# A change to a kernel

A Trainium2 kernel in raw Bass. Each change is traced through the code before it is run; then its result is given, and at the end why.

## The inputs

The reference program's inputs, by name, type and shape:

~~~text
L0_attn_a_x: float32 [2, 1024, 512]
L0_attn_a_w_in: float32 [2560, 512]
L0_attn_a_w_out: float32 [512, 512]
L0_attn_b_Wq1: float32 [512, 512]
L0_attn_b_Wq2: float32 [512, 512]
L0_attn_b_Wk: float32 [512, 512]
L0_attn_b_Wv: float32 [512, 512]
L0_attn_b_Wlam: float32 [512, 16]
L0_attn_b_Wo: float32 [512, 512]
L0_ffn_w_gate_up: float32 [4096, 512]
L0_ffn_w_proj: float32 [512, 2048]
~~~

## The kernel

This version passes the check below. Parts that the changes do not touch are left out, as marked.

~~~python
from contextlib import ExitStack
import concourse.bass as bass
from concourse import mybir
F32 = mybir.dt.float32
F32R = mybir.dt.float32r
BF16 = mybir.dt.bfloat16
F16 = mybir.dt.float16
ALU = mybir.AluOpType
ACT = mybir.ActivationFunctionType
AX = mybir.AxisListType
ds = bass.ds
P = 128
D = 512
NB, S = 2, 1024
NT = NB * S
BLK = 512
NBLK = NT // BLK
TPB = BLK // P
KT = D // P
HEADS, HD = 16, 32
CH = 64
NCH = BLK // CH
HID = 4 * D
MT = HID // P
GROUP = 64
LN_EPS = 1e-5
RMS_EPS = 1.1920928955078125e-07
UP = 1024.0
class Steps:
    def __init__(self, eng, sem, per=0, before=0, turn=0):
        self.eng, self.sem, self.per, self.before, self.turn, self.k = eng, sem, per, before, turn, 0
    def did(self, ins):
        ins.then_inc(self.sem, 1)
        self.k += 1
        return ins
    def value(self):
        return self.before + self.turn * self.per + self.k
    def settle(self):
        self.eng.wait_ge(self.sem, self.value())
class Norm:
    def __init__(self, nc, ctx, tag, core, rows=None):
        sem = lambda n: ctx.enter_context(nc.semaphore(f"{tag}_{n}"))
        sb = lambda n, w, dt=F32: ctx.enter_context(nc.sbuf_tensor(f"{tag}_{n}", [P, w], dt))
        self.core = core
        self.stats_seen = sem("stats_seen")
        self.var_ready, self.root_ready = sem("var_ready"), sem("root_ready")
        self.rows_ready, self.turned, self.high_stored, self.stored = (
            sem("rows_ready"), sem("turned"), sem("high_stored"), sem("stored"))
        self.stats, self.mv = sb("stats", TPB * 6), sb("mv", TPB * 2)
        self.var, self.root, self.inv = sb("var", TPB), sb("root", TPB), sb("inv", TPB)
        self.rows = rows or [sb(f"rows{i}", D) for i in range(2)]
    def dve(self, v, blk, turn, split):
# ... lines 53 to 68 left out
        for t in range(TPB):
            if t >= 2:
                eng.wait_ge(self.turned, turn * TPB + t - 1)
            eng.tensor_scalar(self.rows[t % 2][:, :], x[:, ds(blk * (TPB * D) + t * D, D)],
                              self.mv[:, 2 * t:2 * t + 1], self.inv[:, t:t + 1],
                              ALU.subtract, ALU.mult).then_inc(self.rows_ready, 1)
        if split:
            for t in range(TPB):
                eng.wait_ge(self.high_stored, turn * TPB + t + 1)
                eng.tensor_tensor(self.half(blk, 1, t), self.bank(t), self.half(blk, 0, t),
                                  ALU.subtract).then_inc(self.stored, 1)
    def half(self, blk, which, t):
        h = self.core["hT16"]
        return h[:, ds(blk * (2 * KT * BLK) + which * KT * BLK, KT * BLK)].rearrange(
            "p (k t) -> p k t", k=KT)[:, :, t * P:(t + 1) * P]
    def bank(self, t):
        return self.core["norm_banks"][t % 2][:, :].rearrange("p (k t) -> p k t", k=KT)
    def act(self, eng, blk, turn, split):
        eng.wait_ge(self.var_ready, turn + 1)
        eng.activation(self.root[:, :], self.var[:, :], ACT.Sqrt).then_inc(self.root_ready, 1)
        for t in range(TPB):
            eng.wait_ge(self.turned, turn * TPB + t + 1)
            if split:
                eng.activation(self.half(blk, 0, t), self.bank(t), ACT.Copy).then_inc(self.high_stored, 1)
            else:
                h = self.core["hT"][:, ds(blk * (KT * BLK), KT * BLK)].rearrange(
                    "p (k t) -> p k t", k=KT)[:, :, t * P:(t + 1) * P]
                eng.activation(h, self.bank(t), ACT.Copy).then_inc(self.stored, 1)
    def pe(self, eng, turn):
        for t in range(TPB):
            eng.wait_ge(self.rows_ready, turn * TPB + t + 1)
            if t >= 2:
                eng.wait_ge(self.stored, turn * TPB + t - 1)
            for k in range(KT):
                last = eng.transpose(self.bank(t)[:, k, :], self.rows[t % 2][:, k * P:(k + 1) * P],
                                     self.core["ident"][:, :])
            last.then_inc(self.turned, 1)
def phase_start(nc, core, x_in):
    with ExitStack() as ctx:
        sem = lambda n: ctx.enter_context(nc.semaphore(n))
# ... lines 109 to 113 left out
        def _(sp):
            for i in range(NBLK):
                sp.dma_start(core["x"][:, i * TPB * D:(i + 1) * TPB * D].rearrange("p (t d) -> p t d", t=TPB),
                             x_in[i * BLK:(i + 1) * BLK, :].rearrange("(t p) d -> p t d", p=P)
                             ).then_inc(loaded[i], 16)
        @block.gpsimd
        def _(pool):
            pool.memset(core["ident"][:, :], 0.0).then_inc(zeroed, 1)
            pool.memset(core["ones"][:, :], 1.0).then_inc(ones_ready, 1)
            pool.memset(core["headones"][:, :], 0.0).then_inc(zeroed, 1)
            pool.memset(core["groupones"][:, :], 0.0).then_inc(zeroed, 1)
            pool.wait_ge(zeroed, 3)
            pool.affine_select(out=core["ident"][:, :], in_=core["ident"][:, :], compare_op=ALU.not_equal,
                               fill=1.0, base=0, pattern=[[-1, P]], channel_multiplier=1).then_inc(const_ready, 1)
# ... lines 128 to 148 left out
        def _(act):
            for i in range(NBLK):
                norm.act(act, i, i, False)
        @block.tensor
        def _(pe):
            pe.wait_ge(const_ready, 1)
            for i in range(NBLK):
                if i:
                    pe.wait_ge(norm.stored, i * TPB)
                norm.pe(pe, i)
COL = {n: i * D for i, n in enumerate(("q", "k", "v", "a", "g"))}
PROJ = ("k", "v", "a", "q", "g")
def phase_gated(nc, core, w_inT, w_outT, w_guT, w_pT):
    with ExitStack() as ctx:
        sem = lambda n: ctx.enter_context(nc.semaphore("a_" + n))
        sb = lambda n, w, dt=F32: ctx.enter_context(nc.sbuf_tensor("a_" + n, [P, w], dt))
# ... lines 165 to 180 left out
        w_loaded, wo_loaded = {n: sem("w_loaded_" + n) for n in PROJ}, sem("wo_loaded")
        piece_loaded = sem("piece_loaded")
        proj_done, evac, rms_summed, rms_root, tile_used = (
            sem("proj_done"), sem("evac"), sem("rms_summed"), sem("rms_root"), sem("tile_used"))
# ... lines 185 to 190 left out
        bank = core["banks"]
        NQ = 3
        QB = KT * NQ
        block = ctx.enter_context(nc.Block())
        W = core["W"]
        @block.sync
        def _(sp):
            for n in PROJ:
                sp.dma_start(win[:, :].rearrange("p (k n) -> p k n", k=KT)[:, :, COL[n]:COL[n] + D],
                             w_inT.rearrange("(k p) n -> p k n", p=P)[:, :, COL[n]:COL[n] + D]
                             ).then_inc(w_loaded[n], 16)
            sp.dma_start(wout[:, :].rearrange("p (k n) -> p k n", k=KT),
                         w_outT.rearrange("(k p) n -> p k n", p=P)).then_inc(wo_loaded, 16)
            with sp.Fori(0, NBLK) as i:
                for c in range(KT):
                    for j in range(NQ):
# ... lines 207 to 210 left out
                        else:
                            src = w_pT[ds(i * (KT * P) + c * P, P), :]
                        sp.dma_start(stage[:, :], src).then_inc(piece_loaded, 16)
        @block.tensor
        def _(pe):
            def output(i):
                pe.wait_ge(wo_loaded, 16)
                pe.wait_ge(y_ready, i * KT + KT)
                for t in range(TPB):
                    if t >= 2:
                        pe.wait_ge(out_added, i * TPB + t - 1)
                    for k in range(KT):
                        last = pe.matmul(bank[6 + t % 2][:, :], yT[:, k * BLK + t * P:k * BLK + (t + 1) * P],
                                         wout[:, k * D:(k + 1) * D], start=(k == 0), stop=(k == KT - 1))
                    last.then_inc(out_done, 1)
            def project(i, first):
                for c in range(KT):
                    for j, name in enumerate(PROJ):
                        n = 5 * c + j
                        if first and c == 0:
                            pe.wait_ge(w_loaded[name], 16)
                        back = n - 4
                        pe.wait_ge(evac, i * (6 * KT) + 4 + (
                            6 * (back // 5) + back % 5 + (1 if back % 5 < 3 else 2)))
                        for k in range(KT):
                            last = pe.matmul(bank[n % 4][:, :],
                                             win[:, k * 5 * D + COL[name] + c * P:k * 5 * D + COL[name] + (c + 1) * P],
                                             core["hT"][:, ds(i * (KT * BLK) + k * BLK, BLK)],
                                             start=(k == 0), stop=(k == KT - 1))
                        last.then_inc(proj_done, 1)
                        if 1 <= j <= NQ:
                            m = c * NQ + j - 1
                            pe.wait_ge(w_abs, i * QB + m + 1)
                            pe.wait_ge(scaled, i * QB + m + 1)
                            pe.matmul(bank[5][:, :], core["groupones"][:, :], wabs[m % 2][:, :], start=True,
                                      stop=True).then_inc(group_summed, 1)
                        if j == 1 and c == 1 and not first:
                            norm.pe(pe, i - 1)
                        if j == 4:
                            pe.wait_ge(evac, i * (6 * KT) + 4 + 6 * c + 5)
                            pe.wait_ge(rms_root, i * KT + c + 1)
                            pe.matmul(bank[4][:, :], core["headones"][:, :], qq[:, :], start=True,
                                      stop=True).then_inc(rms_summed, 1)
                    if c == 0 and not first:
                        output(i - 1)
# ... lines 256 to 262 left out
        def _(act):
# ... lines 264 to 266 left out
            def piece(i, n):
                act.wait_ge(piece_loaded, i * (16 * QB) + 16 * n + 16)
                act.wait_ge(made, i * QB + n + 1)
                act.activation(wb[n % 2][:, :], stage[:, :], ACT.Copy).then_inc(w_cast, 1)
                act.wait_ge(w_cast, i * QB + n + 2)
                act.activation(wabs[n % 2][:, :], wb[n % 2][:, :], ACT.Abs).then_inc(w_abs, 1)
                act.activation(sign[n % 2][:, :], wb[n % 2][:, :], ACT.Sign).then_inc(w_sign, 1)
            def turn(i, first):
                for c in range(KT):
                    def take(j):
                        act.wait_ge(proj_done, i * (5 * KT) + 5 * c + j + 1)
                        return bank[(5 * c + j) % 4][:, :]
                    piece(i, c * NQ)
                    src = take(0)
                    act.wait_ge(k_used, i * KT + c + 1)
                    act.activation(k_sb[:, :], src, ACT.Tanh).then_inc(evac, 1)
                    src = take(1)
                    act.wait_ge(tile_used, i * KT + c + 1)
                    act.activation(v_sb[c % 2][:, :], src, ACT.Copy).then_inc(evac, 1)
                    if c == 1 and not first:
                        norm.act(act, i - 1, i - 1, True)
                    piece(i, c * NQ + 1)
                    src = take(2)
                    act.wait_ge(a_used, i * KT + c + 1)
                    act.activation(a_sb[:, :], src, ACT.Sigmoid, bias=core["two"][:, 0:1]).then_inc(evac, 1)
                    src = take(3)
                    act.wait_ge(qq_used, i * KT + c + 1)
                    act.activation(q_sb[:, :], src, ACT.Copy).then_inc(evac, 1)
                    act.activation(qq[:, :], src, ACT.Square).then_inc(evac, 1)
                    piece(i, c * NQ + 2)
                    src = take(4)
                    act.activation(g_sb[c % 2][:, :], src, ACT.Sigmoid).then_inc(evac, 1)
                    act.wait_ge(rms_summed, i * KT + c + 1)
                    act.activation(root[:, :], bank[4][:, :], ACT.Sqrt, bias=core["eps"][:, 0:1],
                                   scale=1.0 / HD).then_inc(rms_root, 1)
            turn(0, True)
            with act.Fori(1, NBLK) as i:
# ... lines 304 to 306 left out
        def _(pool):
            pool.sem_inc(made, 2)
            with pool.Fori(0, NBLK) as i:
                p = Steps(pool, gp, per=3 * QB, turn=i)
                for c in range(KT):
                    for j in range(NQ):
# ... lines 313 to 324 left out
                        else:
                            dst = W[:, ds(i * (KT * D) + (KT * 2 * HID + c * D), D)]
                        pool.tensor_tensor(dst, wb[n % 2][:, :], s, ALU.add).then_inc(made, 1)
                assert p.k == p.per
        @block.vector
# ... lines 330 to 341 left out
            def finish(v, i):
                for t in range(TPB):
                    dve.wait_ge(out_done, i * TPB + t + 1)
                    xt = core["x"][:, ds(i * (TPB * D) + t * D, D)]
                    v.did(dve.tensor_tensor(xt, xt, bank[6 + t % 2][:, :], ALU.add))
                    v.settle()
                    dve.sem_inc(out_added, 1)
            def turn(v, i, first):
                did, settle = v.did, v.settle
                def quantise(n):
                    b = n % 2
                    dve.wait_ge(group_summed, i * QB + n + 1)
                    dve.wait_ge(made, i * QB + n + 1)
                    dve.tensor_scalar(sc[b][:, :], bank[5][:, :], 1.0 / GROUP, 1e-8, ALU.mult,
                                      ALU.max).then_inc(scaled, 1)
                    dve.wait_ge(scaled, i * QB + n + 2)
                    dve.scalar_tensor_tensor(hit[b][:, :], sc[b][:, :], 257.0 / 512, wabs[b][:, :],
                                             ALU.mult, ALU.is_lt).then_inc(hits, 1)
# ... lines 360 to 432 left out
def phase_ffn(nc, core, tag, out):
    with ExitStack() as ctx:
        sem = lambda n: ctx.enter_context(nc.semaphore(f"{tag}_{n}"))
        sb = lambda n, w, dt=F32: ctx.enter_context(nc.sbuf_tensor(f"{tag}_{n}", [P, w], dt))
        h = sb("h", MT * BLK)
        hi, lo = sb("hi", MT * BLK, F16), sb("lo", MT * BLK, F16)
# ... lines 439 to 443 left out
        summed, rooted, scaled, high, low = sem("summed"), sem("rooted"), sem("scaled"), sem("high"), sem("low")
# ... lines 445 to 449 left out
        bank = core["banks"]
# ... lines 451 to 453 left out
        def _(pe):
# ... lines 455 to 457 left out
            def normalise(j):
                if norm:
                    pe.wait_ge(added, j * TPB + 2 * TPB)
                    norm.pe(pe, j)
            def normalised(j):
                if norm:
                    pe.wait_ge(norm.stored, j * TPB + TPB)
            def up(i, before=None):
                for m in range(MT):
# ... lines 467 to 472 left out
                    for dst, col in ((g, m * P), (u, HID + m * P)):
                        for k in range(KT):
                            for half in range(2):
                                last = pe.matmul(dst[:, :], W[:, k * 2 * HID + col:k * 2 * HID + col + P],
                                                 hT[:, ds(i * (2 * KT * BLK) + (half * KT + k) * BLK, BLK)],
                                                 start=(k + half == 0), stop=(k == KT - 1 and half == 1))
                    last.then_inc(made_up, 1)
                    if m == 1 and before is not None:
                        normalise(before)
                if before is not None:
                    normalised(before)
            def sum_squares(i):
                pe.wait_ge(sq_added, i * MT + MT)
                pe.wait_ge(hidden, i * MT + MT + 2)
                pe.matmul(bank[2][:, :], core["ones"][:, :], acc[:, :], start=True, stop=True).then_inc(summed, 1)
            def finish(j, following=None):
                if out is not None:
                    pe.wait_ge(down_loaded, 16)
                for m in range(MT):
                    pe.wait_ge(high, j * MT + m + 1)
                    pe.wait_ge(low, j * MT + m + 1)
                    for t in range(TPB):
                        if m == 0:
# ... lines 496 to 500 left out
                        if m == MT - 1:
                            last.then_inc(down, 1)
                    if m < MT - 1:
                        last.then_inc(halves_read, 1)
                    if m == 1 and following is not None:
                        sum_squares(following)
# ... lines 507 to 517 left out
        def square(act, i, m):
            act.wait_ge(hidden, i * MT + m + 3)
            act.wait_ge(sq_added, i * MT + m - 1) if m >= 2 else None
            act.activation(sq[m % 2][:, :], h[:, m * BLK:(m + 1) * BLK], ACT.Square).then_inc(squared, 1)
        @block.scalar
        def _(act):
            act.sem_inc(rooted, 1)
            def turn(i, first):
# ... lines 526 to 536 left out
                for m in range(MT):
# ... lines 538 to 542 left out
                    act.activation(hi[:, m * BLK:(m + 1) * BLK], h[:, m * BLK:(m + 1) * BLK],
                                   ACT.Copy).then_inc(high, 1)
                if norm and not first:
                    norm.act(act, i - 1, i - 1, False)
# ... lines 547 to 552 left out
        def _(dve):
            dve.sem_inc(added, TPB)
            def finish(v, j):
                for t in range(TPB):
                    dve.wait_ge(down, j * TPB + TPB + t + 1)
                    xt = core["x"][:, ds(j * (TPB * D) + t * D, D)]
                    v.did(dve.scalar_tensor_tensor(xt, bank[4 + t][:, :], 1.0 / UP, xt, ALU.mult, ALU.add))
                    v.settle()
                    dve.sem_inc(added, 1)
                if norm:
                    norm.dve(v, j, j, False)
            def hidden_units(v, i):
                def add_square(m):
                    dve.wait_ge(squared, i * MT + m + 1)
                    if m == 0:
                        dve.tensor_copy(acc[:, :], sq[0][:, :]).then_inc(sq_added, 1)
                    else:
                        dve.wait_ge(sq_added, i * MT + m)
                        dve.tensor_tensor(acc[:, :], acc[:, :], sq[m % 2][:, :], ALU.add).then_inc(sq_added, 1)
# ... lines 572 to 581 left out
                for m in range(MT + 1):
# ... lines 583 to 585 left out
                    if m:
                        a, b = (m - 1) * BLK, m * BLK
                        dve.wait_ge(high, i * MT + m)
                        dve.tensor_tensor(lo[:, a:b], h[:, a:b], hi[:, a:b], ALU.subtract).then_inc(low, 1)
            v = Steps(dve, vec)
            hidden_units(v, 0)
# ... lines 592 to 603 left out
            def _(sp):
                sp.dma_start(core["W_dram"], W[:, :]).then_inc(stored, 16)
                sp.wait_ge(stored, 16)
        else:
            @block.sync
            def _(sp):
                for q in range(4):
                    for part in range(2):
                        cols = slice(part * HID + q * D, part * HID + (q + 1) * D)
                        sp.dma_start(gu[:, :, cols], gu_dram[:, :, cols]).then_inc(quarter_loaded[q], 16)
                sp.dma_start(W[:, KT * 2 * HID:], core["W_dram"][:, KT * 2 * HID:]).then_inc(down_loaded, 16)
                with sp.Fori(0, NBLK) as i:
                    sp.wait_ge(added, i * TPB + 2 * TPB)
                    sp.dma_start(out[ds(i * BLK, BLK), :].rearrange("(t p) d -> p t d", p=P),
                                 core["x"][:, ds(i * (TPB * D), TPB * D)].rearrange("p (t d) -> p t d", t=TPB)
                                 ).then_inc(stored, 16)
                sp.wait_ge(stored, 16 * NBLK)
CQ = S // BLK
QT = S // P
HPT = P // HD
HT = HEADS // HPT
SCALE = 1.0 / HD ** 0.5
STEPS = [(c, kt) for c in range(CQ) for kt in range(TPB * (c + 1))]
ROWS = [(pair, qt, kc) for qt in range(QT) for kc in range(qt // TPB + 1) for pair in range(HPT // 2)]
NS, NR = len(STEPS), len(ROWS)
TILES = NS * HPT
CHUNK_END = [HPT * sum(1 for s in STEPS if s[0] <= c) for c in range(CQ)]
def phase_attention(nc, core, wq1, wq2, wk, wv, wlam, wo):
    with ExitStack() as ctx:
        sem = lambda n: ctx.enter_context(nc.semaphore("b_" + n))
        sb = lambda n, w, dt=F32: ctx.enter_context(nc.sbuf_tensor("b_" + n, [P, w], dt))
        wsl = [sb(f"wsl{i}", KT * P) for i in range(4)]
        lam_all, lam_w, wo_sl = sb("lam_all", KT * HEADS), sb("lam_w", KT * P), sb("wo_sl", D)
        high = [sb(f"high{i}", S, F32R) for i in range(2)]
        low = [sb(f"low{i}", S, F32R) for i in range(2)]
        stack = sb("stack", 3 * HPT * S, F32R)
        vT = [sb(f"vT{i}", BLK) for i in range(CQ)]
        v_rows, lamT, yT = sb("v_rows", S), sb("lamT", S), sb("yT", S)
        prob = [sb(f"prob{i}", BLK) for i in range(2 * HPT)]
        bias = [sb(f"bias{i}", S, BF16) for i in range(2)]
        ones_b, select = sb("ones_b", P, BF16), sb("select", QT)
        maxima = sb("maxima", HPT * QT * CQ)
        rounded, neg2 = sb("rounded", HPT * QT, BF16), sb("neg2", P)
        negT = [sb(f"negT{i}", P, BF16) for i in range(2)]
        ident_b, later_key, mask = sb("ident_b", P, BF16), sb("later_key", P, BF16), sb("mask", P)
        rden, part = sb("rden", BLK), sb("part", BLK)
        w_loaded = [sem(f"w_loaded{i}") for i in range(4)]
        lam_loaded, wo_loaded = sem("lam_loaded"), sem("wo_loaded")
        staged = [sem(f"staged{i}") for i in range(3)]
        lam_w_ready, proj_done, high_done, low_done, vl_done = (
            sem("lam_w_ready"), sem("proj_done"), sem("high_done"), sem("low_done"), sem("vl_done"))
        v_turned, v_ready, row_done, row_max = sem("v_turned"), sem("v_ready"), sem("row_done"), sem("row_max")
        neg_ready, neg_turned, negT_ready, bias_ready = (
            sem("neg_ready"), sem("neg_turned"), sem("negT_ready"), sem("bias_ready"))
        scored, exped, weighed = sem("scored"), sem("exped"), sem("weighed")
        y_taken, y_ready, out_done, out_added = sem("y_taken"), sem("y_ready"), sem("out_done"), sem("out_added")
        vec, nvec, const_ready, pconst = sem("s_vec"), sem("s_nvec"), sem("const_ready"), sem("pconst")
        norm = Norm(nc, ctx, "n2", core, rows=[rden, part])
        bank, x, hT = core["banks"], core["x"], core["hT"]
        block = ctx.enter_context(nc.Block())
        ORDER = ("k", "q1", "v", "lam", "q2")
        PROJS = len(ORDER) * CQ
        def stacked(which, hh, lo, hi):
            at = (which * HPT + hh) * S
            return stack[:, at + lo:at + hi]
        W_AT = {"k": 0, "q1": 1, "v": 2, "q2": 3}
        def kv_head(w, hh):
            return w * (HPT // 2) + hh // 2
        def row_bank(w, n):
            return n % 4 * 2 if w == 0 else 6
        @block.sync
        def _(sp):
            sp.dma_start(lam_all[:, :].rearrange("p (k n) -> p k n", k=KT),
                         wlam.rearrange("(k p) n -> p k n", p=P)).then_inc(lam_loaded, 16)
            with sp.Fori(0, NB) as b:
                with sp.Fori(0, HT) as h:
                    r = sp.snap(b * HT + h)
                    def weights(n, w):
                        sp.dma_start(wsl[n][:, :].rearrange("p (k n) -> p k n", k=KT),
                                     w.rearrange("(k p) n -> p k n", p=P)[:, :, ds(h * P, P)]
                                     ).then_inc(w_loaded[n], 16)
                    for n, w in enumerate((wk, wq1, wv, wq2)):
                        weights(n, w)
                    for which in range(3):
                        sp.wait_ge(low_done, r * 3 * CQ + (which + 1) * CQ)
                        for quarter in range(4):
                            is_low = quarter % 2 if which == 0 else quarter // 2
                            src = (low if is_low else high)[which % 2]
                            for hh in range(HPT):
                                sp.dma_start(
                                    stacked(which, hh, 0, S)[quarter * HD:(quarter + 1) * HD, :].bitcast(F32),
                                    src[hh * HD:(hh + 1) * HD, :].bitcast(F32)).then_inc(staged[which], 16)
                    sp.wait_ge(out_done, r * QT + 1)
                    sp.dma_start(wo_sl[:, :], wo[ds(h * P, P), :]).then_inc(wo_loaded, 16)
        @block.tensor
        def _(pe):
            pe.sem_inc(out_done, 1)
            with pe.Fori(0, NB) as b:
                with pe.Fori(0, HT) as h:
                    r = pe.snap(b * HT + h)
                    R, T = pe.snap(r * (2 * NR)), pe.snap(r * (2 * TILES))
                    for u in range(PROJS):
                        name, c = ORDER[u // CQ], u % CQ
                        if u == 0:
                            pe.wait_ge(out_added, r * QT + 1)
                        if 4 <= u < 8:
                            pe.wait_ge(low_done, r * 3 * CQ + u - 3)
                        if u >= 8:
                            pe.wait_ge(vl_done, r * 4 + u - 7)
                        if c == 0:
                            if name != "lam":
                                pe.wait_ge(w_loaded[W_AT[name]], r * 16 + 16)
                            else:
                                pe.wait_ge(lam_w_ready, r + 1)
                        w = wsl[W_AT[name]] if name != "lam" else lam_w
                        for k in range(KT):
                            last = pe.matmul(bank[u % 4], w[:, k * P:(k + 1) * P],
                                             hT[:, ds(b * (CQ * KT * BLK) + (c * KT + k) * BLK, BLK)],
                                             start=(k == 0), stop=(k == KT - 1))
                        last.then_inc(proj_done, 1)
                    for c in range(CQ):
                        pe.wait_ge(vl_done, r * 4 + c + 1)
                        for t in range(TPB):
                            last = pe.transpose(bank[6 + c][:, t * P:(t + 1) * P],
                                                vT[c][:, t * P:(t + 1) * P], core["ident"][:, :])
                        last.then_inc(v_turned, 1)
                    def row(w, n):
                        pair, qt, kc = ROWS[n]
                        at = row_bank(w, n)
                        if w == 0 and n < 4:
                            pe.wait_ge(v_ready, r * CQ + CQ)
                            pe.wait_ge(low_done, (r + 1) * 3 * CQ)
                        else:
                            pe.wait_ge(row_max, R + (n - 3 if w == 0 else NR + n))
                        hi = min((kc + 1) * BLK, (qt + 1) * P)
                        width, diagonal = hi - kc * BLK, kc == qt // TPB
                        for j in range(2):
                            hh = 2 * pair + j
                            last = pe.matmul(bank[at + j][:, 0:width], stacked(1 + w, hh, qt * P, (qt + 1) * P),
                                             stacked(0, kv_head(w, hh), kc * BLK, hi), start=True, stop=not diagonal)
                            if diagonal:
                                last = pe.matmul(bank[at + j][:, width - P:width], later_key[:, :], ident_b[:, :],
                                                 start=False, stop=True)
                        last.then_inc(row_done, 1)
                    def turn_maxima(w):
                        pe.wait_ge(neg_ready, r * 2 + w + 1)
                        pe.transpose(bank[6][:, 0:P], neg2[:, :], core["ident"][:, :]).then_inc(neg_turned, 1)
                    def scores(w, s):
                        c, kt = STEPS[s]
                        off = max(kt * P - c * BLK, 0)
                        for hh in range(HPT):
                            g = (w * NS + s) * HPT + hh
                            if g >= HPT:
                                pe.wait_ge(exped, T + g - HPT + 1)
                            pe.matmul(bank[hh][:, off:BLK], stacked(0, kv_head(w, hh), kt * P, (kt + 1) * P),
                                      stacked(1 + w, hh, c * BLK + off, (c + 1) * BLK), start=True, stop=False)
                        if kt == 0:
                            pe.wait_ge(bias_ready, r * (2 * CQ) + w * CQ + c + 1)
                        for hh in range(HPT):
                            rows = slice(hh * HD, (hh + 1) * HD)
                            last = pe.matmul(bank[hh][:, off:BLK], ones_b[rows, :],
                                             bias[w][rows, c * BLK + off:(c + 1) * BLK],
                                             start=False, stop=kt < TPB * c)
                            if kt < TPB * c:
                                last.then_inc(scored, 1)
                        if kt >= TPB * c:
                            for hh in range(HPT):
                                pe.matmul(bank[hh][:, off:off + P], ident_b[:, :], later_key[:, :],
                                          start=False, stop=True).then_inc(scored, 1)
                    def weigh(w, s, between=lambda: None):
                        c, kt = STEPS[s]
                        off = max(kt * P - c * BLK, 0)
                        first, final = kt == 0, kt == TPB * (c + 1) - 1
                        if first and w * CQ + c:
                            pe.wait_ge(y_taken, r * (2 * CQ) + w * CQ + c)
                        g = (w * NS + s) * HPT
                        for hh in range(HPT):
                            pe.wait_ge(exped, T + g + hh + 1)
                            pe.matmul(bank[4][hh * HD:(hh + 1) * HD, off:BLK],
                                      v_rows[:, kt * P + kv_head(w, hh) * HD:kt * P + (kv_head(w, hh) + 1) * HD],
                                      prob[(g + hh) % (2 * HPT)][:, off:BLK], start=first, stop=final)
                        between()
                        for hh in range(HPT):
                            pe.matmul(bank[5][hh * HD:(hh + 1) * HD, off:BLK], core["ones"][:, 0:HD],
                                      prob[(g + hh) % (2 * HPT)][:, off:BLK], start=first,
                                      stop=final).then_inc(weighed, 1)
                    for which in range(2):
                        pe.wait_ge(staged[which], (r + 1) * 256)
                    pe.wait_ge(const_ready, 1)
                    for n in range(NR):
                        row(0, n)
                    turn_maxima(0)
                    pe.wait_ge(staged[2], (r + 1) * 256)
                    pe.wait_ge(negT_ready, r * 2 + 1)
                    for s in range(NS):
                        scores(0, s)
                        row(1, 2 * s)
                        if s:
                            weigh(0, s - 1, lambda: row(1, 2 * s + 1))
                        else:
                            row(1, 1)
                    weigh(0, NS - 1)
# ... lines 806 to 813 left out
                    for t in range(QT):
                        if t >= 4:
                            pe.wait_ge(out_added, r * QT + t - 2)
                        pe.matmul(bank[t % 4][:, :], yT[:, t * P:(t + 1) * P], wo_sl[:, :],
                                  start=True, stop=True).then_inc(out_done, 1)
                for j in range(CQ):
                    norm.pe(pe, b * CQ + j)
                    pe.wait_ge(norm.stored, (b * CQ + j) * TPB + TPB)
        @block.scalar
        def _(act):
            with act.Fori(0, NB) as b:
                with act.Fori(0, HT) as h:
                    r = act.snap(b * HT + h)
                    T = act.snap(r * (2 * TILES))
                    def high_half(which, c):
                        u = (which if which < 2 else 4) * CQ + c
                        act.wait_ge(proj_done, r * PROJS + u + 1)
                        if which == 2:
                            act.wait_ge(staged[0], (r + 1) * 256)
                        act.activation(high[which % 2][:, c * BLK:(c + 1) * BLK], bank[u % 4],
                                       ACT.Copy).then_inc(high_done, 1)
                    for which in range(2):
                        for c in range(CQ):
                            high_half(which, c)
                    for c in range(CQ):
                        act.wait_ge(proj_done, r * PROJS + 2 * CQ + c + 1)
                        act.activation(vT[c][:, :], bank[c], ACT.Copy).then_inc(vl_done, 1)
                    for c in range(CQ):
                        act.wait_ge(proj_done, r * PROJS + 3 * CQ + c + 1)
                        act.activation(lamT[:, c * BLK:(c + 1) * BLK], bank[2 + c], ACT.Sigmoid).then_inc(vl_done, 1)
                    for c in range(CQ):
                        high_half(2, c)
                    for c in range(CQ):
                        act.wait_ge(v_turned, r * CQ + c + 1)
                        act.activation(v_rows[:, c * BLK:(c + 1) * BLK], bank[6 + c][:, :],
                                       ACT.Copy).then_inc(v_ready, 1)
                    def maxima_out(w):
                        act.wait_ge(neg_turned, r * 2 + w + 1)
                        act.activation(negT[w][:, :], bank[6][:, 0:P], ACT.Copy).then_inc(negT_ready, 1)
                    for w in range(2):
                        maxima_out(w)
                        for s, (c, kt) in enumerate(STEPS):
                            off = max(kt * P - c * BLK, 0)
                            for hh in range(HPT):
                                g = (w * NS + s) * HPT + hh
                                act.wait_ge(scored, T + g + 1)
                                if g >= 2 * HPT:
                                    act.wait_ge(weighed, T + g - 2 * HPT + 1)
                                act.activation(prob[g % (2 * HPT)][:, off:BLK], bank[hh][:, off:BLK], ACT.Exp,
                                               scale=SCALE).then_inc(exped, 1)
                for j in range(CQ):
                    norm.act(act, b * CQ + j, b * CQ + j, True)
        @block.gpsimd
        def _(pool):
# ... lines 868 to 871 left out
            with pool.Fori(0, NB) as b:
                with pool.Fori(0, HT) as h:
                    r = pool.snap(b * HT + h)
                    T = pool.snap(r * (2 * TILES))
# ... lines 876 to 884 left out
        def _(dve):
# ... lines 886 to 899 left out
            with dve.Fori(0, NB) as b:
                with dve.Fori(0, HT) as h:
                    r = dve.snap(b * HT + h)
                    R, T = dve.snap(r * (2 * NR)), dve.snap(r * (2 * TILES))
                    v = Steps(dve, vec, per=per, before=pre, turn=r)
                    for k in range(KT):
                        last = dve.tensor_copy(
                            lam_w[:, k * P:(k + 1) * P].rearrange("p (h d) -> p h d", h=HPT),
                            lam_all[:, ds(h * HPT + k * HEADS, HPT)].unsqueeze(2).to_broadcast([P, HPT, HD]))
                    last.then_inc(lam_w_ready, 1)
                    for n in range(3 * CQ):
                        which, c = n // CQ, n % CQ
                        u = (which if which < 2 else 4) * CQ + c
                        dve.wait_ge(high_done, r * 3 * CQ + n + 1)
                        dve.tensor_tensor(low[which % 2][:, c * BLK:(c + 1) * BLK], bank[u % 4],
                                          high[which % 2][:, c * BLK:(c + 1) * BLK].bitcast(F32),
                                          ALU.subtract).then_inc(low_done, 1)
                    def row(w, n):
                        pair, qt, kc = ROWS[n]
                        width = min(BLK, (qt + 1) * P - kc * BLK)
                        at = row_bank(w, n)
                        dve.wait_ge(row_done, R + w * NR + n + 1)
                        dve.tensor_reduce(
                            maxima[:, :].rearrange("p (h q c) -> p h q c", h=HPT, q=QT)[:, 2 * pair:2 * pair + 2, qt, kc],
                            core["psum"][:, at * BLK:(at + 2) * BLK].rearrange("p (h k) -> p h k", h=2)[:, :, 0:width],
                            AX.X, ALU.max).then_inc(row_max, 1)
                    def negate(w):
# ... lines 927 to 931 left out
                        v.did(dve.tensor_reduce(part_of[:, 0], maxima[:, :].rearrange(
                            "p (h q c) -> p h q c", h=HPT, q=QT), AX.X, ALU.max, negate=True))
                        v.settle()
                        for n in range(2):
# ... lines 936 to 981 left out
def build(nc, x, w_inT, w_outT, wq1, wq2, wk, wv, wlam, wo, w_guT, w_pT, out, upto=4):
    nc.disable_value_cache = True
    with ExitStack() as ctx:
        sb = lambda n, w, dt=F32: ctx.enter_context(nc.sbuf_tensor(n, [P, w], dt))
        core = {
            "x": sb("x", NT // P * D), "hT": sb("hT", KT * NT),
            "ident": sb("ident", P), "ones": sb("ones", P), "headones": sb("headones", P),
            "groupones": sb("groupones", P, BF16),
            "two": sb("two", 1), "eps": sb("eps", 1), "eps_up": sb("eps_up", 1), "keep": sb("keep", NBLK),
        }
        core["hT16"] = core["hT"][:, :].bitcast(F16)
        core["psum"] = ctx.enter_context(nc.psum_tensor("psum", [P, 8 * BLK], F32))
# ... lines 994 to 997 left out
        core["W_dram"] = nc.dram_tensor("ternary", wide, BF16).ap()
        if upto >= 1:
            with nc.sbuf_tensor("W", wide, BF16) as core["W"]:
# ... lines 1001 to 1005 left out
        if upto >= 4:
            with nc.sbuf_tensor("W2", wide, BF16) as core["W"]:
                phase_ffn(nc, core, "f2", out)
        else:
            with nc.semaphore("dbg") as s, nc.Block() as block:
                @block.sync
                def _(sp):
                    sp.dma_start(out[:, :].rearrange("(t p) d -> p t d", p=P),
                                 core["x"][:, :].rearrange("p (t d) -> p t d", t=NT // P)).then_inc(s, 16)
                    sp.wait_ge(s, 16)
# ... lines 1016 to 1028 left out
def kernel(**inputs):
# ... lines 1030 to 1035 left out
    args = [nc.dram_tensor(n, v.shape, _mybir.dt.from_np(v.dtype), kind="ExternalInput").ap()
            for n, v in arrays.items()]
    out = nc.dram_tensor("out", (NT, D), F32, kind="ExternalOutput").ap()
# ... lines 1039 to 1042 left out
~~~

## The check

Each version is built for the chip and then run in the instruction-level simulator with its race detector on. The run must end, and the outputs must be finite and agree with the reference within bounds. A version can fail by a data race, a semaphore race, a deadlock, NaN or inf, wrong values, a read of memory that it has not written, or a refusal by the build. The simulator fills memory that was never written with NaN and refuses most reads of bytes that still belong to an earlier tile.

## Change 1, to the kernel above

~~~diff
--- before.py
+++ after.py
@@ -634,9 +634,8 @@
         sb = lambda n, w, dt=F32: ctx.enter_context(nc.sbuf_tensor("b_" + n, [P, w], dt))
         wsl = [sb(f"wsl{i}", KT * P) for i in range(4)]
         lam_all, lam_w, wo_sl = sb("lam_all", KT * HEADS), sb("lam_w", KT * P), sb("wo_sl", D)
-        high = [sb(f"high{i}", S, F32R) for i in range(2)]
-        low = [sb(f"low{i}", S, F32R) for i in range(2)]
-        stack = sb("stack", 3 * HPT * S, F32R)
+        kT = [sb(f"kT{w}", S) for w in range(2)]
+        qT = [sb(f"qT{w}", S) for w in range(2)]
         vT = [sb(f"vT{i}", BLK) for i in range(CQ)]
         v_rows, lamT, yT = sb("v_rows", S), sb("lamT", S), sb("yT", S)
         prob = [sb(f"prob{i}", BLK) for i in range(2 * HPT)]
@@ -649,9 +648,8 @@
         rden, part = sb("rden", BLK), sb("part", BLK)
         w_loaded = [sem(f"w_loaded{i}") for i in range(4)]
         lam_loaded, wo_loaded = sem("lam_loaded"), sem("wo_loaded")
-        staged = [sem(f"staged{i}") for i in range(3)]
-        lam_w_ready, proj_done, high_done, low_done, vl_done = (
-            sem("lam_w_ready"), sem("proj_done"), sem("high_done"), sem("low_done"), sem("vl_done"))
+        lam_w_ready, proj_done, vl_done = sem("lam_w_ready"), sem("proj_done"), sem("vl_done")
+        k_ready, q_ready = [sem(f"k_ready{w}") for w in range(2)], sem("q_ready")
         v_turned, v_ready, row_done, row_max = sem("v_turned"), sem("v_ready"), sem("row_done"), sem("row_max")
         neg_ready, neg_turned, negT_ready, bias_ready = (
             sem("neg_ready"), sem("neg_turned"), sem("negT_ready"), sem("bias_ready"))
@@ -663,12 +661,12 @@
         block = ctx.enter_context(nc.Block())
         ORDER = ("k", "q1", "v", "lam", "q2")
         PROJS = len(ORDER) * CQ
-        def stacked(which, hh, lo, hi):
-            at = (which * HPT + hh) * S
-            return stack[:, at + lo:at + hi]
         W_AT = {"k": 0, "q1": 1, "v": 2, "q2": 3}
-        def kv_head(w, hh):
-            return w * (HPT // 2) + hh // 2
+        HEAD_AT = [0, 2, 1, 3]
+        def kv_head(w, j):
+            return w * (HPT // 2) + j % 2
+        def strip(tile, j, lo, hi):
+            return tile[j * HD:(j + 1) * HD, lo:hi]
         def row_bank(w, n):
             return n % 4 * 2 if w == 0 else 6
         @block.sync
@@ -679,20 +677,17 @@
                 with sp.Fori(0, HT) as h:
                     r = sp.snap(b * HT + h)
                     def weights(n, w):
-                        sp.dma_start(wsl[n][:, :].rearrange("p (k n) -> p k n", k=KT),
-                                     w.rearrange("(k p) n -> p k n", p=P)[:, :, ds(h * P, P)]
-                                     ).then_inc(w_loaded[n], 16)
+                        dst = wsl[n][:, :].rearrange("p (k n) -> p k n", k=KT)
+                        src = w.rearrange("(k p) n -> p k n", p=P)[:, :, ds(h * P, P)]
+                        if n in (W_AT["q1"], W_AT["q2"]):
+                            for hh in range(HPT):
+                                sp.dma_start(dst[:, :, hh * HD:(hh + 1) * HD],
+                                             src[:, :, HEAD_AT[hh] * HD:(HEAD_AT[hh] + 1) * HD]
+                                             ).then_inc(w_loaded[n], 16)
+                        else:
+                            sp.dma_start(dst, src).then_inc(w_loaded[n], 16)
                     for n, w in enumerate((wk, wq1, wv, wq2)):
                         weights(n, w)
-                    for which in range(3):
-                        sp.wait_ge(low_done, r * 3 * CQ + (which + 1) * CQ)
-                        for quarter in range(4):
-                            is_low = quarter % 2 if which == 0 else quarter // 2
-                            src = (low if is_low else high)[which % 2]
-                            for hh in range(HPT):
-                                sp.dma_start(
-                                    stacked(which, hh, 0, S)[quarter * HD:(quarter + 1) * HD, :].bitcast(F32),
-                                    src[hh * HD:(hh + 1) * HD, :].bitcast(F32)).then_inc(staged[which], 16)
                     sp.wait_ge(out_done, r * QT + 1)
                     sp.dma_start(wo_sl[:, :], wo[ds(h * P, P), :]).then_inc(wo_loaded, 16)
         @block.tensor
@@ -706,18 +701,23 @@
                         name, c = ORDER[u // CQ], u % CQ
                         if u == 0:
                             pe.wait_ge(out_added, r * QT + 1)
-                        if 4 <= u < 8:
-                            pe.wait_ge(low_done, r * 3 * CQ + u - 3)
+                        if 4 <= u < 6:
+                            for w in range(2):
+                                pe.wait_ge(k_ready[w], r * CQ + u - 3)
+                        if 6 <= u < 8:
+                            pe.wait_ge(q_ready, r * (2 * CQ) + u - 5)
                         if u >= 8:
                             pe.wait_ge(vl_done, r * 4 + u - 7)
                         if c == 0:
                             if name != "lam":
-                                pe.wait_ge(w_loaded[W_AT[name]], r * 16 + 16)
+                                full = 16 * (HPT if name in ("q1", "q2") else 1)
+                                pe.wait_ge(w_loaded[W_AT[name]], r * full + full)
                             else:
                                 pe.wait_ge(lam_w_ready, r + 1)
                         w = wsl[W_AT[name]] if name != "lam" else lam_w
                         for k in range(KT):
-                            last = pe.matmul(bank[u % 4], w[:, k * P:(k + 1) * P],
+                            lhs = w[:, k * P:(k + 1) * P]
+                            last = pe.matmul(bank[u % 4], lhs,
                                              hT[:, ds(b * (CQ * KT * BLK) + (c * KT + k) * BLK, BLK)],
                                              start=(k == 0), stop=(k == KT - 1))
                         last.then_inc(proj_done, 1)
@@ -732,16 +732,17 @@
                         at = row_bank(w, n)
                         if w == 0 and n < 4:
                             pe.wait_ge(v_ready, r * CQ + CQ)
-                            pe.wait_ge(low_done, (r + 1) * 3 * CQ)
+                            pe.wait_ge(k_ready[1], r * CQ + CQ)
                         else:
                             pe.wait_ge(row_max, R + (n - 3 if w == 0 else NR + n))
                         hi = min((kc + 1) * BLK, (qt + 1) * P)
                         width, diagonal = hi - kc * BLK, kc == qt // TPB
                         for j in range(2):
                             hh = 2 * pair + j
-                            last = pe.matmul(bank[at + j][:, 0:width], stacked(1 + w, hh, qt * P, (qt + 1) * P),
-                                             stacked(0, kv_head(w, hh), kc * BLK, hi), start=True, stop=not diagonal)
-                            if diagonal:
+                            last = pe.matmul(bank[at + j][:, 0:width], strip(qT[w], hh, qt * P, (qt + 1) * P),
+                                             strip(kT[w], hh, kc * BLK, hi), start=True, stop=not diagonal)
+                        if diagonal:
+                            for j in range(2):
                                 last = pe.matmul(bank[at + j][:, width - P:width], later_key[:, :], ident_b[:, :],
                                                  start=False, stop=True)
                         last.then_inc(row_done, 1)
@@ -755,8 +756,9 @@
                             g = (w * NS + s) * HPT + hh
                             if g >= HPT:
                                 pe.wait_ge(exped, T + g - HPT + 1)
-                            pe.matmul(bank[hh][:, off:BLK], stacked(0, kv_head(w, hh), kt * P, (kt + 1) * P),
-                                      stacked(1 + w, hh, c * BLK + off, (c + 1) * BLK), start=True, stop=False)
+                        for hh in range(HPT):
+                            pe.matmul(bank[hh][:, off:BLK], strip(kT[w], hh, kt * P, (kt + 1) * P),
+                                      strip(qT[w], hh, c * BLK + off, (c + 1) * BLK), start=True, stop=False)
                         if kt == 0:
                             pe.wait_ge(bias_ready, r * (2 * CQ) + w * CQ + c + 1)
                         for hh in range(HPT):
@@ -779,21 +781,18 @@
                         g = (w * NS + s) * HPT
                         for hh in range(HPT):
                             pe.wait_ge(exped, T + g + hh + 1)
-                            pe.matmul(bank[4][hh * HD:(hh + 1) * HD, off:BLK],
+                            pe.matmul(bank[4][HEAD_AT[hh] * HD:(HEAD_AT[hh] + 1) * HD, off:BLK],
                                       v_rows[:, kt * P + kv_head(w, hh) * HD:kt * P + (kv_head(w, hh) + 1) * HD],
                                       prob[(g + hh) % (2 * HPT)][:, off:BLK], start=first, stop=final)
                         between()
                         for hh in range(HPT):
-                            pe.matmul(bank[5][hh * HD:(hh + 1) * HD, off:BLK], core["ones"][:, 0:HD],
+                            pe.matmul(bank[5][HEAD_AT[hh] * HD:(HEAD_AT[hh] + 1) * HD, off:BLK], core["ones"][:, 0:HD],
                                       prob[(g + hh) % (2 * HPT)][:, off:BLK], start=first,
                                       stop=final).then_inc(weighed, 1)
-                    for which in range(2):
-                        pe.wait_ge(staged[which], (r + 1) * 256)
                     pe.wait_ge(const_ready, 1)
                     for n in range(NR):
                         row(0, n)
                     turn_maxima(0)
-                    pe.wait_ge(staged[2], (r + 1) * 256)
                     pe.wait_ge(negT_ready, r * 2 + 1)
                     for s in range(NS):
                         scores(0, s)
@@ -825,16 +824,17 @@
                 with act.Fori(0, HT) as h:
                     r = act.snap(b * HT + h)
                     T = act.snap(r * (2 * TILES))
-                    def high_half(which, c):
-                        u = (which if which < 2 else 4) * CQ + c
+                    def query(w, c):
+                        u = (4 if w else 1) * CQ + c
                         act.wait_ge(proj_done, r * PROJS + u + 1)
-                        if which == 2:
-                            act.wait_ge(staged[0], (r + 1) * 256)
-                        act.activation(high[which % 2][:, c * BLK:(c + 1) * BLK], bank[u % 4],
-                                       ACT.Copy).then_inc(high_done, 1)
-                    for which in range(2):
-                        for c in range(CQ):
-                            high_half(which, c)
+                        act.activation(qT[w][:, c * BLK:(c + 1) * BLK], bank[u % 4], ACT.Copy).then_inc(q_ready, 1)
+                    for c in range(CQ):
+                        act.wait_ge(proj_done, r * PROJS + c + 1)
+                        act.activation(kT[0][0:P // 2, c * BLK:(c + 1) * BLK], bank[c][0:P // 2, :], ACT.Copy)
+                        act.activation(kT[0][P // 2:P, c * BLK:(c + 1) * BLK], bank[c][0:P // 2, :],
+                                       ACT.Copy).then_inc(k_ready[0], 1)
+                    for c in range(CQ):
+                        query(0, c)
                     for c in range(CQ):
                         act.wait_ge(proj_done, r * PROJS + 2 * CQ + c + 1)
                         act.activation(vT[c][:, :], bank[c], ACT.Copy).then_inc(vl_done, 1)
@@ -842,7 +842,7 @@
                         act.wait_ge(proj_done, r * PROJS + 3 * CQ + c + 1)
                         act.activation(lamT[:, c * BLK:(c + 1) * BLK], bank[2 + c], ACT.Sigmoid).then_inc(vl_done, 1)
                     for c in range(CQ):
-                        high_half(2, c)
+                        query(1, c)
                     for c in range(CQ):
                         act.wait_ge(v_turned, r * CQ + c + 1)
                         act.activation(v_rows[:, c * BLK:(c + 1) * BLK], bank[6 + c][:, :],
@@ -907,13 +907,11 @@
                             lam_w[:, k * P:(k + 1) * P].rearrange("p (h d) -> p h d", h=HPT),
                             lam_all[:, ds(h * HPT + k * HEADS, HPT)].unsqueeze(2).to_broadcast([P, HPT, HD]))
                     last.then_inc(lam_w_ready, 1)
-                    for n in range(3 * CQ):
-                        which, c = n // CQ, n % CQ
-                        u = (which if which < 2 else 4) * CQ + c
-                        dve.wait_ge(high_done, r * 3 * CQ + n + 1)
-                        dve.tensor_tensor(low[which % 2][:, c * BLK:(c + 1) * BLK], bank[u % 4],
-                                          high[which % 2][:, c * BLK:(c + 1) * BLK].bitcast(F32),
-                                          ALU.subtract).then_inc(low_done, 1)
+                    for c in range(CQ):
+                        dve.wait_ge(proj_done, r * PROJS + c + 1)
+                        dve.tensor_copy(kT[1][P // 2:P, c * BLK:(c + 1) * BLK], bank[c][P // 2:P, :])
+                        dve.tensor_copy(kT[1][0:P // 2, c * BLK:(c + 1) * BLK],
+                                        bank[c][P // 2:P, :]).then_inc(k_ready[1], 1)
                     def row(w, n):
                         pair, qt, kc = ROWS[n]
                         width = min(BLK, (qt + 1) * P - kc * BLK)
~~~

### Trace

**Step 1. The hunks in order.**
- Tiles: `high`, `low`, `stack` go. `kT[0..1]` and `qT[0..1]` come, each [128, 1024] F32.
- Semaphores: `staged`, `high_done`, `low_done` go. `k_ready[0..1]` and `q_ready` come.
- Helpers: `stacked` becomes `strip` (32 partitions at 32j). `HEAD_AT = [0, 2, 1, 3]` is new, and `kv_head` uses `j % 2`.
- SP: q1 and q2 weights load by four DMAs each. The staging loop and its `low_done` waits go.
- PE projections: waits become `k_ready` and `q_ready`, and the `w_loaded` target for q becomes 64 per turn.
- PE `row`, `scores`, `weigh`: K=32 operands, the diagonal matmuls after both strips, output strips at `HEAD_AT[hh]`. The `staged` waits go.
- ACT: `query` and the `kT[0]` copies. DVE: the `kT[1]` copies.

**Step 2. Space.** Per partition, 8 KiB + 8 KiB + 48 KiB are removed and 16 KiB added. The total shrinks.

**Step 3. Does the head permutation stay consistent?** Slots 0..3 hold heads 0, 2, 1, 3. The old key head for those was `w*2 + hh//2`, giving 0, 1, 0, 1 for w=0. The new `j % 2` gives 0, 1, 0, 1. `kT[0]` holds projection rows 0:64 twice, so slot 2 (partitions 64:96) reads key head 0 again. `kT[1]` holds rows 64:128 twice, key heads 2, 3, 2, 3. Outputs land at `HEAD_AT[hh]`, the natural order, so `wo_sl` and `lamT` still match. Row maxima and bias strips are indexed by slot, and `scores` reads `bias[w][rows, ...]` by slot. The lines building bias are partly left out, but the printed indexing uses slots throughout.

**Step 4. PSUM in the new copies.** ACT reads `bank[c][0:P // 2, :]` while DVE reads `bank[c][P // 2:P, :]`. These may overlap, on one bank. They are quadrants 0-1 against 2-3, and the Trainium skill's PSUM page measures different quadrants of a bank as clean. All copies write F32 SBUF from quadrant starts 0 or 64. The unsignalled first copy on each engine precedes a second one that increments; ACT and DVE are strict FIFO queues, and the bank-reuse wait at u=4, 5 takes both `k_ready` counts.

**Step 5. Projection waits, turn r=0.** u=0,1 (k) use banks 0,1; u=2,3 (q1) banks 2,3; u=4,5 (v) banks 0,1 after `k_ready[w]` ≥ 1, 2; u=6,7 (lam) banks 2,3 after `q_ready` ≥ 1, 2; u=8,9 (q2) banks 0,1 after `vl_done` ≥ 1, 2. `q_ready` rises 4 a turn, matching `r * (2 * CQ)`. Before `row(0, 0)` the wait `v_ready` ≥ 2 follows `query(1, c)` in ACT order, so both `qT` tiles are written. `k_ready[1]` ≥ 2 covers DVE's tile. The first reads all have a writer.

**Step 6. Row tiles and deadlock.** In `scores`, slot hh writes bank hh from row strip hh, and its bias matmul uses the same strip, so no two 32-row tiles share a bank there. In `row`, j=0 and j=1 use banks `at` and `at + 1`; the full-height diagonal matmul comes after both. In `scores(0, 1)` the waits reach `exped` 4, which ACT supplies from step 0 with no need of `weighed`. At step 2 they reach 8, for tiles 4..7, still below `2 * HPT`. A later step s needs exps of s-1, which need `weigh` of s-3, issued already. No cycle appears.

**Step 7. What went with the removed SP block?** The removed waits were `sp.wait_ge(low_done, r * 3 * CQ + (which + 1) * CQ)` for which = 0, 1, 2. The last required 6 per turn, including both q2 splits. `low_done` for q2 came after `high_done`, which came after `proj_done` of u=8,9. So SP used to reach the next turn only when every projection of this turn had finished reading `wsl[0..3]`. Is another wait left that does this?

The SP body is fully printed. Per turn it now has ten weight DMAs, then `sp.wait_ge(out_done, r * QT + 1)`, then the `wo_sl` DMA. `pe.sem_inc(out_done, 1)` runs once at PE start, and each turn adds QT = 8.
- r=0: the wait is for 1, met by the initial increment, before any projection.
- r=1: the ten weight DMAs are issued at once. The wait for 9 stands after them.

So DMA `wk` for head group 1 goes into `wsl[0]` with nothing waiting for the first `wk` DMA into `wsl[0]`, nor for PE's u=0,1 matmuls, which read `w[:, k * P:(k + 1) * P]` from it. PE itself only waits for `w_loaded[0]` ≥ 16, which does not hold SP back.

**Step 8. Could queue order close it?** Both DMAs are issued by SP. The DMA page says the same engine and queue do not order writes, and that the completion semaphore is the ordering available. Even with FIFO writes, PE's reads at u=0,1 would remain unordered against the second DMA. No line closes this.

**Step 9. A middle turn and the last.** At r=1 the wait for 9 says that turn 0 is finished. SP then issues turn 2's weights while PE may be projecting turn 1 from the same tiles. At r=7 no later weights follow. The fault therefore recurs at every turn but the last.

**Step 10. Semaphore side.** With two turns in flight, `w_loaded[0]` ≥ 16 can be met by increments of either `wk` DMA, and `w_loaded[1]` ≥ 64 by a mixture of eight DMAs. The same missing wait thus also gives a semaphore race. Within one turn the count of 64 is the full total of four DMAs and is sound.

**Step 11. Weighing.** Head order, banks, counts and first writes hold. The lost `low_done` waits leave turn 1's write of `wsl[0]` unordered with turn 0's write and with PE's reads, on every schedule, since the initial `out_done` value satisfies the only wait between. The overlapping memory access comes before the second DMA's completion increment, so the forecast is a data race on `wsl`, with a semaphore race on `w_loaded` as the nearest alternative label. Wrong values would only follow from the race.

Verdict before the run: it fails with a data race (chance of passing: 4 in 100).

### Result

The version failed with a data race.

~~~text
RaceCondition: Single-core race (core 0)
WRITE(b_wsl0) without proper synchronization with prior op READ(b_wsl0) which is PE instruction #2185, but this WRITE is only synchronized with PE instructions through #2180. The current op is SDMA packets on HWDGE queue of SP (qSPDynamicHW) engines 0,1,2,3,4,5,6,7,8,9,10,11,12,13,14,15 (#71 on engine 0).
Prior Instruction I-9879 :  PE Matmult out=[dt.float32@psum_set+512:[[4096, 128], [1, 512]]] in=[dt.float32@hT_set:R[PE_tmp_9877][[8192, 128], [1, 512]], dt.float32@b_wsl0_set:[[512, 128], [1, 128]]] start_tensor_calc=True stop_tensor_calc=False tile_size=(128, 128) tile_position=(0, 0) 
Current Instruction I-9728 :  SP DMACopy out=[dt.float32@b_wsl0_set:[[512, 128], [128, 4], [1, 128]], R64[SP_bcreg0_lo:SP_bcreg0_hi]] in=[dt.float32@in_wk_set:R[SP_tmp_9726][[512, 128], [65536, 4], [1, 128]], R64[SP_bcreg0_lo:SP_bcreg0_hi]] queue=qSPDynamicHW mode=Copy oob_is_err=True cce_op=AluOpType.bypass single_packet=False ant_dge_precooked=True  update:S[b_w_loaded0]+=16
~~~

## Trying a fix

Step 7 found it: the WRITE is SP's `wk` DMA into `b_wsl0`, and the READ, PE #2185, is a `k` projection matmul outside SP's ordering, which ends at #2180. SP must wait for all PROJS projections of earlier turns; one `proj_done` wait covers all four `wsl` tiles.

~~~diff
--- before.py
+++ after.py
@@ -687,4 +687,5 @@
                         else:
                             sp.dma_start(dst, src).then_inc(w_loaded[n], 16)
+                    sp.wait_ge(proj_done, r * PROJS)
                     for n, w in enumerate((wk, wq1, wv, wq2)):
                         weights(n, w)
~~~

PE adds 10 to `proj_done` per turn, in order, after its `w_loaded` waits, so the wait orders each reload after the old reads and writes and keeps turns apart on `w_loaded`. Turn 0 needs 0. Turn r needs only projections of turn r-1, whose weights are already issued, so no cycle forms. Space is unchanged. The remaining risk is a hidden fault in the half-bank copies or the 32-row strips; the recount favours a pass. Chance of passing: 88 in 100.

The patched version passed the check.

The pass confirms that ordering SP's reloads after the earlier projections removes the race, and no second fault shows; the patched version was not run on a chip. It cures the fault. "SP must wait for all PROJS projections" is too strong for `wsl[0]`, which only u=0 and 1 read. A wait before each tile's DMAs, for that tile's last projection of the turn before, would order the reload as well.

## Why change 1 failed

In this kernel's loop, what orders PE's read before SP's later DMA into the same bytes is a semaphore wait. The Trainium skill's DMA page says that a semaphore wait happens on the issuing sequencer before dispatch, and the DMA engines themselves never wait. Before the change, `sp.wait_ge(low_done, r * 3 * CQ + (which + 1) * CQ)` supplied it: its last value followed the q2 projection. A chip could load the next heads' weights mid-projection and give wrong values (not run).

The trace in hindsight. Step 7 decided it: it listed the waits removed with the staging loop and found `out_done` ≥ 1 already met at r=0. The counts recompute: ten weight DMAs per turn, `low_done` 6, `out_done` 9 after turn 0, eight turns, `q_ready` 4 a turn, and `exped` 4 and 8 in step 6. Step 3 leaned on left-out bias lines; the patched version, which keeps the head order, settles its values in the simulator. It settles step 6's deadlock question there too, and step 4's banks only for the checker. The semaphore race of step 10 is absent from the patched version, because each reload now follows every `w_loaded` wait of the turn before.

To carry over. When a block of DMAs is removed from a looping queue, list the waits that go with it and ask which of them kept the next trip's loads off buffers still being read; check that any remaining wait stands before those loads and is not already met, by an initial increment or by an earlier trip, while the buffers are still being read.
